# A change to a kernel

A Trainium2 kernel in Tile for eight cores. Each change is traced through the code before it is run; then its result is given, and at the end why.

## The inputs

From the reference program:

~~~python
kernel_name = 'mk_prb_d1_jaxref_r4_3e92ba'
~~~

The reference program's inputs, by name, type and shape, before any split over the cores:

~~~text
L0_attn_u: bfloat16 [16, 1024, 256]
L0_attn_in_proj_w: bfloat16 [1156, 256]
L0_attn_conv_w: bfloat16 [640, 4]
L0_attn_conv_b: bfloat16 [640]
L0_attn_dt_bias: bfloat16 [4]
L0_attn_A_log: bfloat16 [4]
L0_attn_D: bfloat16 [4]
L0_attn_x_norm_w: bfloat16 [256]
L0_attn_x_norm_b: bfloat16 [256]
L0_attn_rms_w: bfloat16 [512]
L0_attn_out_proj_w: bfloat16 [256, 512]
L0_ffn_w_gate: bfloat16 [704, 256]
L0_ffn_w_up: bfloat16 [704, 256]
L0_ffn_w_down: bfloat16 [256, 704]
~~~

## The kernel

This version passes the check below.

~~~python
import numpy as np
import ml_dtypes
from concourse import bass, mybir
AX = ("core_a", "core_b", "hbm")
BF = mybir.dt.bfloat16
F32 = mybir.dt.float32
U16 = mybir.dt.uint16
OP = mybir.AluOpType
AF = mybir.ActivationFunctionType
XL = mybir.AxisListType.X
GROUP = [list(range(8))]
def input_shard_spec():
    return {
        "L0_attn_u": (AX, None, None),
        "L0_attn_out_proj_w": (AX, None),
        "L0_ffn_w_gate": (AX, None),
        "L0_ffn_w_up": (AX, None),
        "L0_ffn_w_down": (AX, None),
    }
NT = 16
WA = 288
WB = 672
def kernel(tc, ins, outs):
    nc = tc.nc
    V, S, G, T_, SY = nc.vector, nc.scalar, nc.gpsimd, nc.tensor, nc.sync
    u_in = ins["L0_attn_u"]
    out = outs[0]
    ident_np = np.eye(128, dtype=ml_dtypes.bfloat16)
    tri_np = np.triu(np.ones((128, 128))).astype(ml_dtypes.bfloat16)
    sel_np = np.concatenate([np.eye(64), np.eye(64)], axis=0).astype(ml_dtypes.bfloat16)
    consts_dram = nc.inline_tensor(np.concatenate([ident_np, tri_np, sel_np], axis=1), name="consts_it")
    selE_np = np.repeat(sel_np.reshape(128, 2, 32).transpose(0, 2, 1), 64, axis=2).reshape(128, 32 * 128)
    selE_dram = nc.inline_tensor(np.ascontiguousarray(selE_np), name="selE_it")
    from contextlib import ExitStack
    with ExitStack() as es:
        cp = es.enter_context(tc.sbuf_pool(name="cp", bufs=1))
        early = es.enter_context(ExitStack())
        cp2 = es.enter_context(tc.sbuf_pool(name="cp2", bufs=1, side="right"))
        w1 = early.enter_context(tc.sbuf_pool(name="w1", bufs=1))
        wk = early.enter_context(tc.sbuf_pool(name="wke", bufs=2))
        pmm = es.enter_context(tc.psum_pool(name="pmm", bufs=2))
        pff = es.enter_context(tc.psum_pool(name="pff", bufs=2))
        ptp = es.enter_context(tc.psum_pool(name="ptp", bufs=1))
        py = es.enter_context(tc.psum_pool(name="py", bufs=1))
        pst = es.enter_context(tc.psum_pool(name="pst", bufs=1))
        pod = es.enter_context(tc.psum_pool(name="pod", bufs=1))
        S.preload_act_table_set("natural_log_exp_and_others")
        pid = nc.sync.partition_id()
        rowsA = w1.tile([128, 256], BF, name="rowsA")
        rowsB = w1.tile([20, 256], BF, name="rowsB")
        wip = ins["L0_attn_in_proj_w"]
        xt = cp.tile([128, NT, 256], BF, name="xt")
        SY.dma_start(out=rowsA[0:64, :], in_=wip[bass.ds(pid * 64, 64), :])
        SY.dma_start(out=rowsA[64:128, :], in_=wip[bass.ds(pid * 64 + 512, 64), :])
        SY.dma_start(out=rowsB[0:16, :], in_=wip[bass.ds(pid * 16 + 1024, 16), :])
        SY.dma_start(out=rowsB[16:20, :], in_=wip[1152:1156, :])
        consts = cp.tile([128, 320], BF, name="consts")
        S.dma_start(out=consts[:], in_=consts_dram[:, :])
        ident = consts[:, 0:128]
        tri = consts[:, 128:256]
        sel = consts[:, 256:320]
        groups = [(b, hf) for hf in range(2) for b in range(2)]
        for (b, hf) in groups:
            t0 = b * 8 + hf * 4
            S.dma_start(
                out=xt[:, t0:t0 + 4, :],
                in_=u_in[b, hf * 512:(hf + 1) * 512, :].rearrange("(t p) d -> p t d", p=128),
            )
        gu = w1.tile([88, 2, 256], BF, name="gu")
        SY.dma_start(out=gu[:, 0, :], in_=ins["L0_ffn_w_gate"][:, :])
        SY.dma_start(out=gu[:, 1, :], in_=ins["L0_ffn_w_up"][:, :])
        wd = w1.tile([32, 704], BF, name="wd")
        SY.dma_start(out=wd[:], in_=ins["L0_ffn_w_down"][:, :])
        wo = w1.tile([32, 512], BF, name="wo")
        SY.dma_start(out=wo[:], in_=ins["L0_attn_out_proj_w"][:, :])
        def bcast_rows(dram1d, n, name):
            t = w1.tile([128, n], BF, name=name + "_b")
            G.dma_start(out=t[:], in_=dram1d[:].partition_broadcast(128))
            return t
        vrow = w1.tile([1, 2, 256], BF, name="vrow")
        cbx = cp.tile([1, 512], BF, name="cbx")
        rmsw = w1.tile([128, 4], BF, name="rmsw")
        cwx = w1.tile([128, 4, 4], BF, name="cwx")
        cwbc = w1.tile([128, 2, 4], BF, name="cwbc")
        cbbc16 = w1.tile([128, 2], BF, name="cbbc16")
        with nc.allow_non_contiguous_dma("small parameter loads"):
            dtb = bcast_rows(ins["L0_attn_dt_bias"], 4, "dtb")
            alog = bcast_rows(ins["L0_attn_A_log"], 4, "alog")
            dsk = bcast_rows(ins["L0_attn_D"], 4, "dsk")
            cw = ins["L0_attn_conv_w"]
            cb = ins["L0_attn_conv_b"]
            G.dma_start(out=cwx[:], in_=cw[0:512, :].rearrange("(m p) k -> p m k", p=128))
            G.dma_start(out=cwbc[0:64, :, :], in_=cw[512:640, :].rearrange("(c p) k -> p c k", p=64))
            G.dma_start(out=cbbc16[0:64, :], in_=cb[512:640].rearrange("(c p) -> p c", p=64))
            G.dma_start(out=vrow[:, 0, :], in_=ins["L0_attn_x_norm_w"][:].unsqueeze(0))
            G.dma_start(out=vrow[:, 1, :], in_=ins["L0_attn_x_norm_b"][:].unsqueeze(0))
            G.dma_start(out=cbx[:], in_=cb[0:512].unsqueeze(0))
            G.dma_start(out=rmsw[:], in_=ins["L0_attn_rms_w"][:].rearrange("(c p) -> p c", p=128))
        selE = w1.tile([128, 4096], BF, name="selE")
        SY.dma_start(out=selE[:], in_=selE_dram[:, :])
        V.tensor_copy(cwbc[64:128, :, :], cwbc[0:64, :, :])
        V.tensor_copy(cbbc16[64:128, :], cbbc16[0:64, :])
        ones = cp.tile([128, 128], BF, name="ones")
        V.memset(ones[:], 1.0)
        wsend = cp.tile([128, WA], BF, name="wsend")
        wsend2 = cp.tile([128, WB], BF, name="wsend2")
        wz = cp.tile([128, 2, 8, 64], BF, name="wz")
        wx = cp.tile([128, 2, 8, 64], BF, name="wx")
        wbc = cp.tile([128, 2, 8, 16], BF, name="wbc")
        wb = cp.tile([128, 8, WB], BF, name="wb")
        mhalf = cp.tile([128, 4], F32, name="mhalf")
        G.memset(mhalf[:], -0.5)
        def rsqrt(ap, n, c):
            G.tensor_tensor(ap, ap, mhalf[0:n, 0:c], OP.pow)
        def rsqrt_act(ap, eps):
            S.activation(ap, ap, AF.Ln, bias=eps)
            S.activation(ap, ap, AF.Exp, scale=-0.5)
        junk = w1.tile([128, 512], BF, name="junk")
        ss = w1.tile([128, 3], F32, name="ss")
        rn = w1.tile([128, 3], F32, name="rn")
        S.activation(junk[:, 0:256], rowsA[:], AF.Square, accum_out=ss[:, 0:1])
        S.activation(junk[0:20, 0:256], rowsB[:], AF.Square, accum_out=ss[0:20, 1:2])
        S.activation(junk[0:32, :], wo[:], AF.Square, accum_out=ss[0:32, 2:3])
        wAs = w1.tile([128, 256], BF, name="wAs")
        wBs = w1.tile([20, 256], BF, name="wBs")
        for (n, c, src, dst) in ((128, 0, rowsA, wAs), (20, 1, rowsB, wBs)):
            V.tensor_scalar(rn[0:n, c:c + 1], ss[0:n, c:c + 1], 1e-12, None, OP.max)
            rsqrt_act(rn[0:n, c:c + 1], 0.0)
            V.tensor_scalar(dst[:].rearrange("p (i b) -> p b i", i=16),
                            src[:].rearrange("p (b i) -> p b i", i=16),
                            rn[0:n, c:c + 1], 1.0 / 16.0, OP.mult, OP.mult)
        wdt = cp.tile([128, 2, 4], BF, name="wdt")
        wsv = wsend[:].rearrange("p (k o) -> p k o", k=2)
        tpa = ptp.tile([128, 2, 256], BF, tag="tp", name="tpa")
        for k in range(2):
            T_.transpose(tpa[:, k, 0:128], wAs[:, k * 128:(k + 1) * 128], ident)
            T_.transpose(tpa[:, k, 128:148], wBs[:, k * 128:(k + 1) * 128], ident[0:20, 0:20])
        V.tensor_copy(wsv, tpa[:, :, 0:144])
        V.tensor_copy(wdt[:], tpa[:, :, 144:148])
        with tc.collective(replica_groups=GROUP, shared_outs=[wz[:], wx[:], wbc[:]], sems=1) as cc:
            n1 = 0
            for (dst, o0, o1) in ((wbc, 128, 144), (wx, 64, 128), (wz, 0, 64)):
                n1 += cc.remote_dma_broadcast_einops(dst[:], wsv[:, :, o0:o1], remote_sem=cc.sems[0],
                                                     repeat="R p k o -> S p k R o")
            cc.wait_inc(cc.sems[0], n1, acquire=[wz[:], wx[:], wbc[:]])
        vperm = w1.tile([1, 2, 256], BF, name="vperm")
        for j in range(2):
            V.tensor_copy(vperm[:, j, :].rearrange("p (i b) -> p b i", i=16),
                          vrow[:, j, :].rearrange("p (b i) -> p b i", i=16))
        pv = pst.tile([128, 512], F32, tag="st", name="pv")
        for j in range(2):
            for k in range(2):
                T_.matmul(pv[:, j * 2 + k:j * 2 + k + 1], lhsT=vperm[:, j, k * 128:(k + 1) * 128],
                          rhs=ones[0:1, 0:1], start=True, stop=True)
        xnwb = cp.tile([128, 4], F32, name="xnwb")
        V.tensor_copy(xnwb[:], pv[:, 0:4])
        cbbc = cp.tile([128, 2], F32, name="cbbc")
        V.tensor_copy(cbbc[:], cbbc16[:])
        aneg = cp.tile([128, 4], F32, name="aneg")
        S.activation(aneg[:], alog[:], AF.Exp)
        V.tensor_scalar(aneg[:], aneg[:], -1.0, None, OP.mult)
        dtbf = cp.tile([128, 4], F32, name="dtbf")
        V.tensor_copy(dtbf[:], dtb[:])
        uT = cp.tile([128, 2, 2048], BF, name="uT")
        xqT = cp.tile([128, 2, 2048], BF, name="xqT")
        xns = []
        for gi, (b, hf) in enumerate(groups):
            t0 = b * 8 + hf * 4
            st6 = wk.tile([128, 4, 6], F32, name="st6")
            mv = wk.tile([128, 4, 2], F32, name="mv")
            for j in range(4):
                V.bn_stats(st6[:, j, :], xt[:, t0 + j, :])
                V.bn_aggr(mv[:, j, :], st6[:, j, :])
            rs = wk.tile([128, 4, 1], F32, name="rs")
            V.tensor_scalar(rs[:], mv[:, :, 1:2], 1e-5, None, OP.add)
            rsqrt_act(rs[:, :, 0], 0.0)
            r2 = wk.tile([128, 4, 1], F32, name="r2")
            V.tensor_tensor(r2[:], mv[:, :, 1:2], rs[:], OP.mult)
            V.tensor_tensor(r2[:], r2[:], rs[:], OP.mult)
            V.tensor_scalar(r2[:], r2[:], 1e-5, None, OP.add)
            rsqrt_act(r2[:, :, 0], 0.0)
            xn = w1.tile([128, 4, 16, 16], BF, name=f"xn{gi}")
            xns.append(xn)
            un = wk.tile([128, 4, 256], BF, name="un")
            for j in range(4):
                V.tensor_scalar(xn[:, j, :, :].rearrange("p i b -> p b i"),
                                xt[:, t0 + j, :].rearrange("p (b i) -> p b i", i=16),
                                mv[:, j, 0:1], rs[:, j, :], OP.subtract, OP.mult)
                S.activation(un[:, j, :], xn[:, j, :, :].rearrange("p i b -> p (i b)"), AF.Copy, scale=r2[:, j, :])
            tok = slice(b * 1024 + hf * 512, b * 1024 + hf * 512 + 512)
            tp = pff.tile([128, 2, 512], BF, tag="ff", name="tpu")
            for k in range(2):
                for j in range(4):
                    T_.transpose(tp[:, k, j * 128:(j + 1) * 128], un[:, j, k * 128:(k + 1) * 128], ident)
                S.activation(uT[:, k, tok], tp[:, k, :], AF.Identity, bias=xnwb[:, 2 + k:3 + k], scale=xnwb[:, k:k + 1])
        dtp = pst.tile([128, 512], F32, tag="st", name="dtp")
        for T in range(NT):
            for k in range(2):
                T_.matmul(dtp[:, T * 4:T * 4 + 4], lhsT=uT[:, k, T * 128:(T + 1) * 128], rhs=wdt[:, k, :],
                          start=(k == 0), stop=(k == 1))
        v = w1.tile([128, 16, 4], F32, name="v")
        V.tensor_tensor(v[:], dtp[:, 0:64].rearrange("p (t h) -> p t h", h=4),
                        dtbf[:].unsqueeze(1).broadcast_to([128, 16, 4]), OP.add)
        e1 = w1.tile([128, 16, 4], F32, name="e1")
        V.scalar_tensor_tensor(e1[:], v[:], -1.0, v[:], OP.mult, OP.min)
        S.activation(e1[:], e1[:], AF.Exp)
        S.activation(e1[:], e1[:], AF.Ln, bias=1.0)
        dt = w1.tile([128, 16, 4], F32, name="dt")
        V.scalar_tensor_tensor(dt[:], v[:], 0.0, e1[:], OP.max, OP.add)
        dA = w1.tile([128, 16, 4], F32, name="dA")
        V.tensor_tensor(dA[:], dt[:], aneg[:].unsqueeze(1).broadcast_to([128, 16, 4]), OP.mult)
        hi = w1.tile([128, 64], BF, name="hi")
        lo = w1.tile([128, 64], BF, name="lo")
        dAf = dA[:].rearrange("p t h -> p (t h)")
        V.tensor_copy(hi[:], dAf)
        V.tensor_tensor(lo[:], dAf, hi[:], OP.subtract)
        lnd = w1.tile([128, 64], F32, name="lnd")
        V.tensor_scalar(lnd[:], dt[:].rearrange("p t h -> p (t h)"), 1e-37, None, OP.max)
        S.activation(lnd[:], lnd[:], AF.Ln)
        ct = pst.tile([128, 512], F32, tag="st", name="ct")
        for (c, lw) in ((0, tri), (64, ones[:])):
            T_.matmul(ct[:, c:c + 64], lhsT=lw, rhs=hi[:], start=True, stop=False)
            T_.matmul(ct[:, c:c + 64], lhsT=lw, rhs=lo[:], start=False, stop=True)
        nb = w1.tile([128, 64], F32, name="nb")
        V.tensor_tensor(nb[:], lnd[:], ct[:, 0:64], OP.subtract)
        split = w1.tile([128, 2, 128], BF, name="split")
        for (q, src) in ((0, ct[:, 0:64]), (1, nb[:])):
            V.tensor_copy(split[:, q, 0:64], src)
            V.tensor_tensor(split[:, q, 64:128], src, split[:, q, 0:64], OP.subtract)
        tps = ptp.tile([128, 2, 128], BF, tag="tp", name="tps")
        for q in range(2):
            T_.transpose(tps[:, q, :], split[:, q, :], ident)
        cnT = w1.tile([128, 2, 128], BF, name="cnT")
        V.tensor_copy(cnT[:], tps[:])
        we = w1.tile([128, 64], F32, name="we")
        V.tensor_tensor(we[:], nb[:], ct[:, 64:128], OP.add)
        wj = cp.tile([128, 64], F32, name="wj")
        S.activation(wj[:], we[:], AF.Exp)
        dec = w1.tile([128, 32], F32, name="dec")
        for b in range(2):
            S.activation(dec[b * 64:(b + 1) * 64, :], ct[b * 64:(b + 1) * 64, 64 + b * 32:96 + b * 32], AF.Exp)
        sdiag = cp.tile([128, 32, 128], BF, name="sdiag")
        for q in range(4):
            G.tensor_tensor(sdiag[:, q * 8:(q + 1) * 8, :], ident.unsqueeze(1).broadcast_to([128, 8, 128]),
                            dec[:, q * 8:(q + 1) * 8].unsqueeze(2).broadcast_to([128, 8, 128]), OP.mult)
        Et = cp.tile([128, 8, 512], BF, name="Et")
        Lt = cp.tile([128, NT, 512], BF, name="Lt")
        last_exp = None
        ring = [(py, "y"), (pod, "od"), (pst, "st")]
        rp = 0
        for t in range(8):
            for b in range(3):
                pool, tag = ring[rp % 3]
                rp += 1
                cbp = pool.tile([128, 512], F32, tag=tag, name="cbp")
                if b == 2:
                    for h in range(4):
                        T_.matmul(cbp[:, h * 128:(h + 1) * 128],
                                  lhsT=selE[:, (t * 4 + h) * 128:(t * 4 + h + 1) * 128], rhs=cnT[:, 0, :],
                                  start=True, stop=True)
                    last_exp = S.activation(Et[:, t, :], cbp[:], AF.Exp)
                    continue
                T = b * 8 + t
                for h in range(4):
                    c = T * 4 + h
                    hs = slice(h * 128, (h + 1) * 128)
                    T_.matmul(cbp[:, hs], lhsT=sel[:, c:c + 1].broadcast_to([128, 128]), rhs=cnT[:, 0, :],
                              start=True, stop=False)
                    T_.matmul(cbp[:, hs], lhsT=cnT[:, 1, :], rhs=sel[:, c:c + 1].broadcast_to([128, 128]),
                              start=False, stop=True)
                S.activation(Lt[:, T, :], cbp[:], AF.Exp)
                lv = Lt[:, T, :].rearrange("p (h i) -> p h i", h=4)
                G.affine_select(out=lv, in_=lv, pattern=[[0, 4], [1, 128]], compare_op=OP.is_ge, fill=0.0,
                                base=0, channel_multiplier=-1)
        def wquant(src3, n, nb, dst3, nm):
            am = w1.tile([n, nb], F32, name=nm + "_am")
            V.tensor_reduce(am[:], src3, XL, OP.max, apply_absolute_value=True)
            sc = w1.tile([n, nb], F32, name=nm + "_sc")
            V.tensor_scalar(sc[:], am[:], 1.0 / 6.0, 1e-12, OP.mult, OP.max)
            iv = w1.tile([n, nb], F32, name=nm + "_iv")
            V.reciprocal(iv[:], sc[:])
            V.tensor_scalar(iv[:], iv[:], 1.0 - 2.0 ** -21, None, OP.mult)
            scb = sc[:].unsqueeze(2).broadcast_to([n, nb, 16])
            a = w1.tile([n, nb, 16], F32, name=nm + "_a")
            V.tensor_tensor(a[:], src3, iv[:].unsqueeze(2).broadcast_to([n, nb, 16]), OP.mult)
            m = w1.tile([n, nb, 16], BF, name=nm + "_m")
            V.tensor_copy(m[:], a[:])
            mi = m[:].bitcast(U16)
            V.tensor_scalar(mi, mi, 0x7F80, None, OP.bitwise_and)
            V.tensor_scalar(m[:], m[:], 1.0, 96.0, OP.max, OP.mult)
            d = w1.tile([n, nb, 16], F32, name=nm + "_d")
            V.scalar_tensor_tensor(d[:], m[:], 65536.0, a[:], OP.mult, OP.subtract)
            V.scalar_tensor_tensor(d[:], m[:], 65536.0, d[:], OP.mult, OP.subtract)
            V.tensor_tensor(dst3, d[:], scb, OP.mult)
        guq = w1.tile([88, 2, 256], BF, name="guq")
        for g in range(2):
            wquant(gu[:, g, :].rearrange("p (b i) -> p b i", i=16), 88, 16,
                   guq[:, g, :].rearrange("p (i b) -> p b i", i=16), f"gq{g}")
        wdq = w1.tile([32, 16, 48], BF, name="wdq")
        G.memset(wdq[:], 0.0)
        wquant(wd[:].rearrange("p (b i) -> p b i", i=16), 32, 44,
               wdq[:, :, 0:44].rearrange("p i b -> p b i"), "dq")
        won = w1.tile([32, 512], BF, name="won")
        V.tensor_scalar(rn[0:32, 2:3], ss[0:32, 2:3], 1e-12, None, OP.max)
        rsqrt_act(rn[0:32, 2:3], 0.0)
        V.tensor_scalar(won[:], wo[:], rn[0:32, 2:3], None, OP.mult)
        tpb = ptp.tile([128, 4, 88], BF, tag="tp", name="tpb")
        for g in range(2):
            for k in range(2):
                T_.transpose(tpb[:, g * 2 + k, :], guq[:, g, k * 128:(k + 1) * 128], ident[0:88, 0:88])
        V.tensor_copy(wsend2[:, 0:352].rearrange("p (a n) -> p a n", n=88), tpb[:])
        tpc = ptp.tile([128, 10, 32], BF, tag="tp", name="tpc")
        wdqf = wdq[:].rearrange("p i b -> p (i b)")
        for c in range(4):
            T_.transpose(tpc[:, c, :], won[:, c * 128:(c + 1) * 128], ident[0:32, 0:32])
        for c in range(6):
            T_.transpose(tpc[:, 4 + c, :], wdqf[:, c * 128:(c + 1) * 128], ident[0:32, 0:32])
        V.tensor_tensor(wsend2[:, 352:480].rearrange("p (c n) -> p c n", n=32), tpc[:, 0:4, :],
                        rmsw[:].unsqueeze(2).broadcast_to([128, 4, 32]), OP.mult)
        V.tensor_copy(wsend2[:, 480:672].rearrange("p (c n) -> p c n", n=32), tpc[:, 4:10, :])
        with tc.collective(replica_groups=GROUP, shared_outs=[wb[:]], sems=1) as cc:
            n2 = cc.remote_dma_broadcast_einops(wb[:], wsend2[:], remote_sem=cc.sems[0], repeat="R p f -> S p R f")
            cc.wait_inc(cc.sems[0], n2, acquire=[wb[:]])
        def quant(src, nt, nb, dst, nm, last):
            tr = wk.tile([128, nt, 8, nb], BF, name=nm + "_tr")
            ab = wk.tile([128, nt, 16, nb], BF, name=nm + "_m")
            V.tensor_scalar(ab[:].bitcast(U16), src.bitcast(U16), 0x7FFF, None, OP.bitwise_and)
            V.tensor_tensor(tr[:], ab[:, :, 0:8, :], ab[:, :, 8:16, :], OP.max)
            V.tensor_tensor(tr[:, :, 0:4, :], tr[:, :, 0:4, :], tr[:, :, 4:8, :], OP.max)
            V.tensor_tensor(tr[:, :, 0:2, :], tr[:, :, 0:2, :], tr[:, :, 2:4, :], OP.max)
            sc = wk.tile([128, nt, 1, nb], BF, name=nm + "_sc")
            V.tensor_tensor(sc[:], tr[:, :, 0:1, :], tr[:, :, 1:2, :], OP.max)
            V.tensor_scalar(sc[:], sc[:], 1.0 / 6.0, 1e-12, OP.mult, OP.max)
            inv = wk.tile([128, nt, 1, nb], BF, name=nm + "_inv")
            with nc.allow_low_precision("bf16 scale"):
                V.reciprocal(inv[:], sc[:])
            a = wk.tile([128, nt, 16, nb], BF, name=nm + "_a")
            V.tensor_tensor(a[:], src, inv[:].broadcast_to([128, nt, 16, nb]), OP.mult)
            m = wk.tile([128, nt, 16, nb], BF, name=nm + "_m")
            V.tensor_scalar(m[:].bitcast(U16), a[:].bitcast(U16), 0x7F80, None, OP.bitwise_and)
            V.tensor_scalar(m[:], m[:], 1.0, 96.0, OP.max, OP.mult)
            V.tensor_tensor(a[:], m[:], a[:], OP.subtract)
            V.tensor_tensor(m[:], m[:], a[:], OP.subtract)
            last.tensor_tensor(dst, m[:], sc[:].broadcast_to([128, nt, 16, nb]), OP.mult)
        for gi, (b, hf) in enumerate(groups):
            xq = wk.tile([128, 4, 16, 16], BF, name="xq")
            quant(xns[gi][:], 4, 16, xq[:], "x", V)
            tok = slice(b * 1024 + hf * 512, b * 1024 + hf * 512 + 512)
            tp = ptp.tile([128, 2, 512], BF, tag="tp", name="tpq")
            for k in range(2):
                for j in range(4):
                    T_.transpose(tp[:, k, j * 128:(j + 1) * 128],
                                 xq[:, j, k * 8:(k + 1) * 8, :].rearrange("p i b -> p (i b)"), ident)
            S.copy(xqT[:, :, tok], tp[:])
        diagx = cp.tile([128, 16, 128], BF, name="diagx")
        diagbc = cp.tile([128, 8, 128], BF, name="diagbc")
        dI = cp.tile([128, 4, 128], BF, name="dI")
        for (dst, w, n) in ((diagx, cwx[:].rearrange("p m k -> p (m k)"), 16),
                            (diagbc, cwbc[:].rearrange("p m k -> p (m k)"), 8), (dI, dsk[:], 4)):
            G.tensor_tensor(dst[:], ident.unsqueeze(1).broadcast_to([128, n, 128]),
                            w.unsqueeze(2).broadcast_to([128, n, 128]), OP.mult)
        def after_exp(inst):
            tc.add_manual_dep(inst.ins, last_exp.ins.name,
                              mybir.DependencyInfo(mybir.DependencyClass.NoSync, mybir.DependencyReason.DATA),
                              reason="keep one activation table")
            return inst
        early.close()
        wk = es.enter_context(tc.sbuf_pool(name="wk", bufs=2, reuse_waits="tile"))
        px = [cp.tile([128, 4, 1027], BF, name=f"px{b}") for b in range(2)]
        pbc = cp.tile([128, 2, 1027], BF, name="pbc")
        for b in range(2):
            G.memset(px[b][:, :, 0:3], 0.0)
        G.memset(pbc[:, :, 0:3], 0.0)
        ctz = [cp.tile([128, 1024], BF, name=f"ctz{b}") for b in range(2)]
        bwz = [[cp.tile([128, 4, 128], BF, name=f"bwz{b}{i}") for i in range(2)] for b in range(2)]
        for b in range(2):
            G.memset(ctz[b][:], 0.0)
            for i in range(2):
                G.memset(bwz[b][i][:], 0.0)
        hdq = [cp.tile([128, 2, 16, 48], BF, name=f"hdq{i}") for i in range(2)]
        for i in range(2):
            G.memset(hdq[i][:], 0.0)
        osend = [cp.tile([128, 2, 256], BF, name=f"osend{c}") for c in range(2)]
        every = [cp.tile([128, 8, 512], BF, name=f"every{c}") for c in range(2)]
        sprev = None
        for hf in range(2):
            zs = []
            for b in range(2):
                tok = slice(b * 1024 + hf * 512, b * 1024 + hf * 512 + 512)
                loc = slice(3 + hf * 512, 3 + hf * 512 + 512)
                bc = pmm.tile([128, 512], F32, tag="mm", name="bcp")
                for k in range(2):
                    T_.matmul(bc[:], lhsT=wbc[:, k, :, :].rearrange("p r o -> p (r o)"), rhs=uT[:, k, tok], start=(k == 0), stop=(k == 1))
                for c in range(2):
                    S.copy(pbc[b * 64:(b + 1) * 64, c, loc], bc[c * 64:(c + 1) * 64, :])
                for m in range(4):
                    pp = pmm.tile([128, 512], F32, tag="mm", name="ppx")
                    for k in range(2):
                        T_.matmul(pp[:], lhsT=wx[:, k, 2 * m:2 * m + 2, :].rearrange("p r o -> p (r o)"), rhs=uT[:, k, tok],
                                  start=(k == 0), stop=(k == 1))
                    S.copy(px[b][:, m, loc], pp[:])
                z = wk.tile([128, 4, 512], BF, name=f"zs{b}")
                for m in range(4):
                    pp = pmm.tile([128, 512], F32, tag="mm", name="ppz")
                    for k in range(2):
                        T_.matmul(pp[:], lhsT=wz[:, k, 2 * m:2 * m + 2, :].rearrange("p r o -> p (r o)"), rhs=uT[:, k, tok],
                                  start=(k == 0), stop=(k == 1))
                    after_exp(S.activation(z[:, m, :], pp[:], AF.Silu))
                zs.append(z)
            bct = wk.tile([128, 512], BF, name="bct")
            for c in range(2):
                pp = pmm.tile([128, 512], F32, tag="mm", name="ppc")
                for k in range(4):
                    T_.matmul(pp[:], lhsT=diagbc[:, c * 4 + k, :], rhs=pbc[:, c, hf * 512 + k:hf * 512 + k + 512],
                              start=(k == 0), stop=(k == 3))
                if c == 0:
                    after_exp(S.activation(bct[:], pp[:], AF.Silu, bias=cbbc[:, 0:1]))
                else:
                    for b in range(2):
                        bs = slice(b * 64, b * 64 + 64)
                        after_exp(S.activation(ctz[b][bs, hf * 512:(hf + 1) * 512], pp[bs, :], AF.Silu,
                                               bias=cbbc[bs, 1:2]))
            for ts in range(4):
                t = hf * 4 + ts
                lt = slice(ts * 128, (ts + 1) * 128)
                xs = []
                for b in range(2):
                    xc = pmm.tile([128, 512], F32, tag="mm", name="xc")
                    for m in range(4):
                        T_.matmul(xc[:, m * 128:(m + 1) * 128], lhsT=ones[0:1, :], rhs=cbx[:, m * 128:(m + 1) * 128],
                                  start=True, stop=False)
                        for k in range(4):
                            T_.matmul(xc[:, m * 128:(m + 1) * 128],
                                      lhsT=px[b][:, m, t * 128 + k:t * 128 + k + 128],
                                      rhs=diagx[:, m * 4 + k, :], start=False, stop=(k == 3))
                    x_ = wk.tile([128, 512], BF, name=f"xs{b}")
                    after_exp(S.activation(x_[:], xc[:], AF.Silu))
                    xs.append(x_)
                btok = wk.tile([128, 128], BF, name="btok")
                tpB = ptp.tile([128, 128], BF, tag="tp", name="tpB")
                T_.transpose(tpB[:], bct[:, lt], ident)
                V.tensor_copy(btok[:], tpB[:])
                sc = pst.tile([128, 512], F32, tag="st", name="sc")
                scs = wk.tile([128, 256], BF, name="scs")
                for b in range(2):
                    T_.matmul(sc[:, b * 128:(b + 1) * 128], lhsT=bct[:, lt], rhs=ctz[b][:, t * 128:(t + 1) * 128],
                              start=True, stop=True)
                S.copy(scs[:], sc[:, 0:256])
                att = []
                for b in range(2):
                    a_ = wk.tile([128, 4, 128], BF, name=f"att{b}")
                    V.tensor_tensor(a_[:], scs[:, b * 128:(b + 1) * 128].unsqueeze(1).broadcast_to([128, 4, 128]),
                                    Lt[:, b * 8 + t, :].rearrange("p (h i) -> p h i", h=4), OP.mult)
                    att.append(a_)
                if t > 0:
                    cth = []
                    for b in range(2):
                        c_ = wk.tile([128, 4, 128], BF, name=f"cth{b}")
                        G.tensor_tensor(c_[:], ctz[b][:, t * 128:(t + 1) * 128].unsqueeze(1).broadcast_to([128, 4, 128]),
                                        Et[:, t, :].rearrange("p (h i) -> p h i", h=4), OP.mult)
                        cth.append(c_)
                if t < 7:
                    bw = []
                    for b in range(2):
                        T = b * 8 + t
                        w_ = bwz[b][t % 2]
                        G.tensor_tensor(w_[:, :, b * 64:(b + 1) * 64], btok[:, b * 64:(b + 1) * 64].unsqueeze(1).broadcast_to([128, 4, 64]),
                                        wj[:, T * 4:T * 4 + 4].unsqueeze(2).broadcast_to([128, 4, 64]), OP.mult)
                        bw.append(w_)
                gs = []
                rsq = pst.tile([128, 512], F32, tag="st", name="rsq")
                for b in range(2):
                    bs = slice(b * 64, b * 64 + 64)
                    y = py.tile([128, 512], F32, tag="y", name="y")
                    for h in range(4):
                        hs = slice(h * 128, (h + 1) * 128)
                        T_.matmul(y[:, hs], lhsT=xs[b][:, hs], rhs=att[b][:, h, :], start=True, stop=False)
                        T_.matmul(y[:, hs], lhsT=xs[b][:, hs], rhs=dI[:, h, :], start=False, stop=(t == 0))
                        if t > 0:
                            T_.matmul(y[:, hs], lhsT=sprev[:, hs], rhs=cth[b][:, h, :], start=False, stop=True)
                    g_ = wk.tile([128, 4, 128], BF, name=f"g{b}")
                    V.tensor_tensor(g_[:], y[:].rearrange("p (h i) -> p h i", h=4), zs[b][:, :, lt], OP.mult)
                    gs.append(g_)
                    gq = wk.tile([128, 4, 128], BF, name=f"gq{b}")
                    G.tensor_tensor(gq[:], g_[:], g_[:], OP.mult)
                    for h in range(4):
                        T_.matmul(rsq[:, b:b + 1], lhsT=gq[:, h, :], rhs=ones[:, 0:1], start=(h == 0), stop=(h == 3))
                rr = wk.tile([128, 2], F32, name="rr")
                V.tensor_scalar(rr[:], rsq[:, 0:2], 1.0 / 512.0, 1e-5, OP.mult, OP.add)
                rsqrt(rr[:], 128, 2)
                if t < 7:
                    sp = pst.tile([128, 512], F32, tag="st", name="sp")
                    for h in range(4):
                        hs = slice(h * 128, (h + 1) * 128)
                        if t > 0:
                            T_.matmul(sp[:, hs], lhsT=sdiag[:, t * 4 + h, :], rhs=sprev[:, hs], start=True, stop=False)
                        for b in range(2):
                            T_.matmul(sp[:, hs], lhsT=bw[b][:, h, :], rhs=xs[b][:, hs], start=(t == 0 and b == 0),
                                      stop=(b == 1))
                    sn = wk.tile([128, 512], BF, name="sn")
                    S.copy(sn[:], sp[:])
                    sprev = sn
                h16 = wk.tile([128, 2, 16, 44], BF, name="h16")
                for b in range(2):
                    ttok = slice(b * 1024 + t * 128, b * 1024 + t * 128 + 128)
                    for hh in range(2):
                        pg = pff.tile([128, 352], F32, tag="ff", name="pg")
                        pu = pff.tile([128, 352], F32, tag="ff", name="pu")
                        for (pt, off) in ((pg, 0), (pu, 176)):
                            for k in range(2):
                                T_.matmul(pt[:], lhsT=xqT[:, k, ttok],
                                          rhs=wb[:, hh * 4:(hh + 1) * 4, off + k * 88:off + k * 88 + 88],
                                          start=(k == 0), stop=(k == 1))
                        sg = wk.tile([128, 352], BF, name="sg")
                        after_exp(S.activation(sg[:], pg[:], AF.Silu))
                        V.tensor_tensor(h16[:, b, :, hh * 22:(hh + 1) * 22].rearrange("p i b -> p b i"),
                                        pu[:].rearrange("p (b i) -> p b i", i=16),
                                        sg[:].rearrange("p (b i) -> p b i", i=16), OP.mult)
                hq = hdq[t % 2]
                quant(h16[:], 2, 44, hq[:, :, :, 0:44], "h", G)
                for b in range(2):
                    T = b * 8 + t
                    hqf = hq[:, b, :, :].rearrange("p i b -> p (i b)")
                    tph = ptp.tile([128, 768], BF, tag="tp", name="tph")
                    for c in range(6):
                        T_.transpose(tph[:, c * 128:(c + 1) * 128], hqf[:, c * 128:(c + 1) * 128], ident)
                    hT = wk.tile([128, 768], BF, name="hT")
                    S.copy(hT[:], tph[:])
                    od = pod.tile([128, 512], F32, tag="od", name="od")
                    for h in range(4):
                        T_.matmul(od[:, 0:256], lhsT=gs[b][:, h, :],
                                  rhs=wb[:, :, 352 + h * 32:352 + (h + 1) * 32], start=(h == 0), stop=(h == 3))
                    for c in range(6):
                        T_.matmul(od[:, 256:512], lhsT=hT[:, c * 128:(c + 1) * 128],
                                  rhs=wb[:, :, 480 + c * 32:480 + (c + 1) * 32], start=(c == 0), stop=False)
                    T_.matmul(od[:, 256:512], lhsT=ident, rhs=xt[:, T, :], start=False, stop=True)
                    t1 = wk.tile([128, 256], F32, name="t1")
                    S.activation(t1[:], od[:, 0:256], AF.Copy, scale=rr[:, b:b + 1])
                    V.tensor_tensor(osend[t % 2][:, b, :], od[:, 256:512], t1[:], OP.add)
                ev = every[t % 2]
                with tc.collective(replica_groups=GROUP, shared_outs=[ev[:]], sems=1) as cc:
                    n = cc.remote_dma_broadcast_einops(ev[:], osend[t % 2][:].rearrange("p b f -> p (b f)"),
                                                       remote_sem=cc.sems[0], repeat="R p f -> S p R f")
                    cc.wait_inc(cc.sems[0], n, acquire=[ev[:]])
                SY.dma_start(out=out.rearrange("a (t p) f -> p t a f", p=128)[:, t, :, :],
                             in_=ev[:].rearrange("p r (b f) -> p (r b) f", b=2))
~~~

## The check

Each version is built for the chip and then run in the instruction-level simulator with its race detector on. The run must end, and the outputs must be finite and agree with the reference within bounds. A version can fail by a data race, a semaphore race, a deadlock, NaN or inf, wrong values, a read of memory that it has not written, or a refusal by the build. The simulator fills memory that was never written with NaN and refuses most reads of bytes that still belong to an earlier tile. Tile gives a tile its slot at its first write; tiles of one tag take their slots in the order in which the code first writes them, while other ready work may be reordered; a deadlock over slots is found when the kernel is built.

## Change 1, to the kernel above

~~~diff
--- before.py
+++ after.py
@@ -69,8 +69,8 @@
         gu = w1.tile([88, 2, 256], BF, name="gu")
         SY.dma_start(out=gu[:, 0, :], in_=ins["L0_ffn_w_gate"][:, :])
         SY.dma_start(out=gu[:, 1, :], in_=ins["L0_ffn_w_up"][:, :])
-        wd = w1.tile([32, 704], BF, name="wd")
-        SY.dma_start(out=wd[:], in_=ins["L0_ffn_w_down"][:, :])
+        wd = w1.tile([128, 176], BF, name="wd")
+        SY.dma_start(out=wd[:], in_=ins["L0_ffn_w_down"][:, :].rearrange("r (q f) -> (r q) f", q=4))
         wo = w1.tile([32, 512], BF, name="wo")
         SY.dma_start(out=wo[:], in_=ins["L0_attn_out_proj_w"][:, :])
         def bcast_rows(dram1d, n, name):
@@ -102,8 +102,8 @@
         V.tensor_copy(cbbc16[64:128, :], cbbc16[0:64, :])
         ones = cp.tile([128, 128], BF, name="ones")
         V.memset(ones[:], 1.0)
-        wsend = cp.tile([128, WA], BF, name="wsend")
-        wsend2 = cp.tile([128, WB], BF, name="wsend2")
+        wsend = w1.tile([128, WA], BF, name="wsend")
+        wsend2 = w1.tile([128, WB], BF, name="wsend2")
         wz = cp.tile([128, 2, 8, 64], BF, name="wz")
         wx = cp.tile([128, 2, 8, 64], BF, name="wx")
         wbc = cp.tile([128, 2, 8, 16], BF, name="wbc")
@@ -161,10 +161,15 @@
         V.tensor_scalar(aneg[:], aneg[:], -1.0, None, OP.mult)
         dtbf = cp.tile([128, 4], F32, name="dtbf")
         V.tensor_copy(dtbf[:], dtb[:])
+        px = [cp.tile([128, 4, 1027], BF, name=f"px{b}") for b in range(2)]
+        pbc = cp.tile([128, 2, 1027], BF, name="pbc")
+        for b in range(2):
+            G.memset(px[b][:, :, 0:3], 0.0)
+        G.memset(pbc[:, :, 0:3], 0.0)
         uT = cp.tile([128, 2, 2048], BF, name="uT")
         xqT = cp.tile([128, 2, 2048], BF, name="xqT")
         xns = []
-        for gi, (b, hf) in enumerate(groups):
+        def layernorm(gi, b, hf):
             t0 = b * 8 + hf * 4
             st6 = wk.tile([128, 4, 6], F32, name="st6")
             mv = wk.tile([128, 4, 2], F32, name="mv")
@@ -179,20 +184,45 @@
             V.tensor_tensor(r2[:], r2[:], rs[:], OP.mult)
             V.tensor_scalar(r2[:], r2[:], 1e-5, None, OP.add)
             rsqrt_act(r2[:, :, 0], 0.0)
-            xn = w1.tile([128, 4, 16, 16], BF, name=f"xn{gi}")
+            xn = (w1, cp)[gi // 2].tile([128, 4, 16, 16], BF, name=f"xn{gi}")
             xns.append(xn)
-            un = wk.tile([128, 4, 256], BF, name="un")
+            rd = wk.tile([128, 4, 128], BF, name="rd")
+            G.tensor_tensor(rd[:], ident.unsqueeze(1).broadcast_to([128, 4, 128]),
+                            r2[:].broadcast_to([128, 4, 128]), OP.mult)
             for j in range(4):
                 V.tensor_scalar(xn[:, j, :, :].rearrange("p i b -> p b i"),
                                 xt[:, t0 + j, :].rearrange("p (b i) -> p b i", i=16),
                                 mv[:, j, 0:1], rs[:, j, :], OP.subtract, OP.mult)
-                S.activation(un[:, j, :], xn[:, j, :, :].rearrange("p i b -> p (i b)"), AF.Copy, scale=r2[:, j, :])
             tok = slice(b * 1024 + hf * 512, b * 1024 + hf * 512 + 512)
-            tp = pff.tile([128, 2, 512], BF, tag="ff", name="tpu")
             for k in range(2):
+                tp = pff.tile([128, 512], F32, tag="ff", name="tpu")
                 for j in range(4):
-                    T_.transpose(tp[:, k, j * 128:(j + 1) * 128], un[:, j, k * 128:(k + 1) * 128], ident)
-                S.activation(uT[:, k, tok], tp[:, k, :], AF.Identity, bias=xnwb[:, 2 + k:3 + k], scale=xnwb[:, k:k + 1])
+                    T_.matmul(tp[:, j * 128:(j + 1) * 128],
+                              lhsT=xn[:, j, k * 8:(k + 1) * 8, :].rearrange("p i b -> p (i b)"),
+                              rhs=rd[:, j, :], start=True, stop=True)
+                S.activation(uT[:, k, tok], tp[:], AF.Identity, bias=xnwb[:, 2 + k:3 + k], scale=xnwb[:, k:k + 1])
+        def project(b, hf):
+            tok = slice(b * 1024 + hf * 512, b * 1024 + hf * 512 + 512)
+            loc = slice(3 + hf * 512, 3 + hf * 512 + 512)
+            bc = pmm.tile([128, 512], F32, tag="mm", name="bcp")
+            for k in range(2):
+                T_.matmul(bc[:], lhsT=wbc[:, k, :, :].rearrange("p r o -> p (r o)"), rhs=uT[:, k, tok],
+                          start=(k == 0), stop=(k == 1))
+            for c in range(2):
+                S.copy(pbc[b * 64:(b + 1) * 64, c, loc], bc[c * 64:(c + 1) * 64, :])
+            for m in range(4):
+                pp = pmm.tile([128, 512], F32, tag="mm", name="ppx")
+                for k in range(2):
+                    T_.matmul(pp[:], lhsT=wx[:, k, 2 * m:2 * m + 2, :].rearrange("p r o -> p (r o)"), rhs=uT[:, k, tok],
+                              start=(k == 0), stop=(k == 1))
+                S.copy(px[b][:, m, loc], pp[:])
+        with tc.manual_schedule(engines={mybir.EngineType.PE}):
+            layernorm(0, 0, 0)
+            layernorm(1, 1, 0)
+            project(0, 0)
+            layernorm(2, 0, 1)
+            project(1, 0)
+            layernorm(3, 1, 1)
         dtp = pst.tile([128, 512], F32, tag="st", name="dtp")
         for T in range(NT):
             for k in range(2):
@@ -292,22 +322,25 @@
             V.scalar_tensor_tensor(d[:], m[:], 65536.0, a[:], OP.mult, OP.subtract)
             V.scalar_tensor_tensor(d[:], m[:], 65536.0, d[:], OP.mult, OP.subtract)
             V.tensor_tensor(dst3, d[:], scb, OP.mult)
-        guq = w1.tile([88, 2, 256], BF, name="guq")
-        for g in range(2):
-            wquant(gu[:, g, :].rearrange("p (b i) -> p b i", i=16), 88, 16,
-                   guq[:, g, :].rearrange("p (i b) -> p b i", i=16), f"gq{g}")
+        guq = w1.tile([88, 32, 16], BF, name="guq")
+        wquant(gu[:].rearrange("p g (b i) -> p (g b) i", i=16), 88, 32, guq[:], "gq")
         wdq = w1.tile([32, 16, 48], BF, name="wdq")
         G.memset(wdq[:], 0.0)
-        wquant(wd[:].rearrange("p (b i) -> p b i", i=16), 32, 44,
-               wdq[:, :, 0:44].rearrange("p i b -> p b i"), "dq")
+        wdf = w1.tile([128, 11, 16], BF, name="wdf")
+        wquant(wd[:].rearrange("p (b i) -> p b i", i=16), 128, 11, wdf[:], "dq")
+        wdr = w1.tile([32, 44, 16], BF, name="wdr")
+        SY.dma_start(out=wdr[:], in_=wdf[:].rearrange("p b i -> p (b i)"))
+        V.tensor_copy(wdq[:, :, 0:44], wdr[:].rearrange("p b i -> p i b"))
         won = w1.tile([32, 512], BF, name="won")
         V.tensor_scalar(rn[0:32, 2:3], ss[0:32, 2:3], 1e-12, None, OP.max)
         rsqrt_act(rn[0:32, 2:3], 0.0)
         V.tensor_scalar(won[:], wo[:], rn[0:32, 2:3], None, OP.mult)
+        guqp = w1.tile([88, 2, 256], BF, name="guqp")
+        G.tensor_copy(guqp[:].rearrange("p g (i b) -> p g b i", i=16), guq[:].rearrange("p (g b) i -> p g b i", g=2))
         tpb = ptp.tile([128, 4, 88], BF, tag="tp", name="tpb")
         for g in range(2):
             for k in range(2):
-                T_.transpose(tpb[:, g * 2 + k, :], guq[:, g, k * 128:(k + 1) * 128], ident[0:88, 0:88])
+                T_.transpose(tpb[:, g * 2 + k, :], guqp[:, g, k * 128:(k + 1) * 128], ident[0:88, 0:88])
         V.tensor_copy(wsend2[:, 0:352].rearrange("p (a n) -> p a n", n=88), tpb[:])
         tpc = ptp.tile([128, 10, 32], BF, tag="tp", name="tpc")
         wdqf = wdq[:].rearrange("p i b -> p (i b)")
@@ -321,30 +354,46 @@
         with tc.collective(replica_groups=GROUP, shared_outs=[wb[:]], sems=1) as cc:
             n2 = cc.remote_dma_broadcast_einops(wb[:], wsend2[:], remote_sem=cc.sems[0], repeat="R p f -> S p R f")
             cc.wait_inc(cc.sems[0], n2, acquire=[wb[:]])
-        def quant(src, nt, nb, dst, nm, last):
-            tr = wk.tile([128, nt, 8, nb], BF, name=nm + "_tr")
-            ab = wk.tile([128, nt, 16, nb], BF, name=nm + "_m")
-            V.tensor_scalar(ab[:].bitcast(U16), src.bitcast(U16), 0x7FFF, None, OP.bitwise_and)
-            V.tensor_tensor(tr[:], ab[:, :, 0:8, :], ab[:, :, 8:16, :], OP.max)
+        def qtile(nm, nt, ni, nb):
+            t = wk.tile([128, 88 * ni], BF, name=nm)
+            return t[:, 0:nt * ni * nb].rearrange("p (t i b) -> p t i b", t=nt, i=ni)
+        def quant(src, nt, nb, dst, last):
+            tr = qtile("q_tr", nt, 8, nb)
+            ab = qtile("q_m", nt, 16, nb)
+            V.tensor_scalar(ab.bitcast(U16), src.bitcast(U16), 0x7FFF, None, OP.bitwise_and)
+            V.tensor_tensor(tr, ab[:, :, 0:8, :], ab[:, :, 8:16, :], OP.max)
             V.tensor_tensor(tr[:, :, 0:4, :], tr[:, :, 0:4, :], tr[:, :, 4:8, :], OP.max)
             V.tensor_tensor(tr[:, :, 0:2, :], tr[:, :, 0:2, :], tr[:, :, 2:4, :], OP.max)
-            sc = wk.tile([128, nt, 1, nb], BF, name=nm + "_sc")
-            V.tensor_tensor(sc[:], tr[:, :, 0:1, :], tr[:, :, 1:2, :], OP.max)
-            V.tensor_scalar(sc[:], sc[:], 1.0 / 6.0, 1e-12, OP.mult, OP.max)
-            inv = wk.tile([128, nt, 1, nb], BF, name=nm + "_inv")
+            sc = qtile("q_sc", nt, 1, nb)
+            V.tensor_tensor(sc, tr[:, :, 0:1, :], tr[:, :, 1:2, :], OP.max)
+            V.tensor_scalar(sc, sc, 1.0 / 6.0, 1e-12, OP.mult, OP.max)
+            inv = qtile("q_inv", nt, 1, nb)
             with nc.allow_low_precision("bf16 scale"):
-                V.reciprocal(inv[:], sc[:])
-            a = wk.tile([128, nt, 16, nb], BF, name=nm + "_a")
-            V.tensor_tensor(a[:], src, inv[:].broadcast_to([128, nt, 16, nb]), OP.mult)
-            m = wk.tile([128, nt, 16, nb], BF, name=nm + "_m")
-            V.tensor_scalar(m[:].bitcast(U16), a[:].bitcast(U16), 0x7F80, None, OP.bitwise_and)
-            V.tensor_scalar(m[:], m[:], 1.0, 96.0, OP.max, OP.mult)
-            V.tensor_tensor(a[:], m[:], a[:], OP.subtract)
-            V.tensor_tensor(m[:], m[:], a[:], OP.subtract)
-            last.tensor_tensor(dst, m[:], sc[:].broadcast_to([128, nt, 16, nb]), OP.mult)
-        for gi, (b, hf) in enumerate(groups):
-            xq = wk.tile([128, 4, 16, 16], BF, name="xq")
-            quant(xns[gi][:], 4, 16, xq[:], "x", V)
+                V.reciprocal(inv, sc)
+            a = qtile("q_a", nt, 16, nb)
+            V.tensor_tensor(a, src, inv.broadcast_to([128, nt, 16, nb]), OP.mult)
+            m = qtile("q_m", nt, 16, nb)
+            V.tensor_scalar(m.bitcast(U16), a.bitcast(U16), 0x7F80, None, OP.bitwise_and)
+            V.tensor_scalar(m, m, 1.0, 96.0, OP.max, OP.mult)
+            V.tensor_tensor(a, m, a, OP.subtract)
+            V.tensor_tensor(m, m, a, OP.subtract)
+            last.tensor_tensor(dst, m, sc.broadcast_to([128, nt, 16, nb]), OP.mult)
+        diagx = cp.tile([128, 16, 128], BF, name="diagx")
+        diagbc = cp.tile([128, 8, 128], BF, name="diagbc")
+        dI = cp.tile([128, 4, 128], BF, name="dI")
+        for (dst, w, n) in ((diagx, cwx[:].rearrange("p m k -> p (m k)"), 16),
+                            (diagbc, cwbc[:].rearrange("p m k -> p (m k)"), 8), (dI, dsk[:], 4)):
+            for q in range(0, n, 4):
+                G.tensor_tensor(dst[:, q:q + 4, :], ident.unsqueeze(1).broadcast_to([128, 4, 128]),
+                                w[:, q:q + 4].unsqueeze(2).broadcast_to([128, 4, 128]), OP.mult)
+        def after_exp(inst):
+            tc.add_manual_dep(inst.ins, last_exp.ins.name,
+                              mybir.DependencyInfo(mybir.DependencyClass.NoSync, mybir.DependencyReason.DATA),
+                              reason="keep one activation table")
+            return inst
+        def quant_x(gi, b, hf):
+            xq = wk.tile([128, 4, 16, 16], BF, name="xq", bufs=1)
+            quant(xns[gi][:], 4, 16, xq[:], V)
             tok = slice(b * 1024 + hf * 512, b * 1024 + hf * 512 + 512)
             tp = ptp.tile([128, 2, 512], BF, tag="tp", name="tpq")
             for k in range(2):
@@ -352,25 +401,8 @@
                     T_.transpose(tp[:, k, j * 128:(j + 1) * 128],
                                  xq[:, j, k * 8:(k + 1) * 8, :].rearrange("p i b -> p (i b)"), ident)
             S.copy(xqT[:, :, tok], tp[:])
-        diagx = cp.tile([128, 16, 128], BF, name="diagx")
-        diagbc = cp.tile([128, 8, 128], BF, name="diagbc")
-        dI = cp.tile([128, 4, 128], BF, name="dI")
-        for (dst, w, n) in ((diagx, cwx[:].rearrange("p m k -> p (m k)"), 16),
-                            (diagbc, cwbc[:].rearrange("p m k -> p (m k)"), 8), (dI, dsk[:], 4)):
-            G.tensor_tensor(dst[:], ident.unsqueeze(1).broadcast_to([128, n, 128]),
-                            w.unsqueeze(2).broadcast_to([128, n, 128]), OP.mult)
-        def after_exp(inst):
-            tc.add_manual_dep(inst.ins, last_exp.ins.name,
-                              mybir.DependencyInfo(mybir.DependencyClass.NoSync, mybir.DependencyReason.DATA),
-                              reason="keep one activation table")
-            return inst
         early.close()
         wk = es.enter_context(tc.sbuf_pool(name="wk", bufs=2, reuse_waits="tile"))
-        px = [cp.tile([128, 4, 1027], BF, name=f"px{b}") for b in range(2)]
-        pbc = cp.tile([128, 2, 1027], BF, name="pbc")
-        for b in range(2):
-            G.memset(px[b][:, :, 0:3], 0.0)
-        G.memset(pbc[:, :, 0:3], 0.0)
         ctz = [cp.tile([128, 1024], BF, name=f"ctz{b}") for b in range(2)]
         bwz = [[cp.tile([128, 4, 128], BF, name=f"bwz{b}{i}") for i in range(2)] for b in range(2)]
         for b in range(2):
@@ -383,22 +415,15 @@
         osend = [cp.tile([128, 2, 256], BF, name=f"osend{c}") for c in range(2)]
         every = [cp.tile([128, 8, 512], BF, name=f"every{c}") for c in range(2)]
         sprev = None
+        quant_x(0, 0, 0)
+        quant_x(1, 1, 0)
         for hf in range(2):
             zs = []
+            if hf == 1:
+                for b in range(2):
+                    project(b, 1)
             for b in range(2):
                 tok = slice(b * 1024 + hf * 512, b * 1024 + hf * 512 + 512)
-                loc = slice(3 + hf * 512, 3 + hf * 512 + 512)
-                bc = pmm.tile([128, 512], F32, tag="mm", name="bcp")
-                for k in range(2):
-                    T_.matmul(bc[:], lhsT=wbc[:, k, :, :].rearrange("p r o -> p (r o)"), rhs=uT[:, k, tok], start=(k == 0), stop=(k == 1))
-                for c in range(2):
-                    S.copy(pbc[b * 64:(b + 1) * 64, c, loc], bc[c * 64:(c + 1) * 64, :])
-                for m in range(4):
-                    pp = pmm.tile([128, 512], F32, tag="mm", name="ppx")
-                    for k in range(2):
-                        T_.matmul(pp[:], lhsT=wx[:, k, 2 * m:2 * m + 2, :].rearrange("p r o -> p (r o)"), rhs=uT[:, k, tok],
-                                  start=(k == 0), stop=(k == 1))
-                    S.copy(px[b][:, m, loc], pp[:])
                 z = wk.tile([128, 4, 512], BF, name=f"zs{b}")
                 for m in range(4):
                     pp = pmm.tile([128, 512], F32, tag="mm", name="ppz")
@@ -500,6 +525,8 @@
                     sn = wk.tile([128, 512], BF, name="sn")
                     S.copy(sn[:], sp[:])
                     sprev = sn
+                if t in (1, 2):
+                    quant_x(1 + t, t - 1, 1)
                 h16 = wk.tile([128, 2, 16, 44], BF, name="h16")
                 for b in range(2):
                     ttok = slice(b * 1024 + t * 128, b * 1024 + t * 128 + 128)
@@ -517,7 +544,7 @@
                                         pu[:].rearrange("p (b i) -> p b i", i=16),
                                         sg[:].rearrange("p (b i) -> p b i", i=16), OP.mult)
                 hq = hdq[t % 2]
-                quant(h16[:], 2, 44, hq[:, :, :, 0:44], "h", G)
+                quant(h16[:], 2, 44, hq[:, :, :, 0:44], G)
                 for b in range(2):
                     T = b * 8 + t
                     hqf = hq[:, b, :, :].rearrange("p i b -> p (i b)")
~~~

### Trace

1. Hunks in order.
 - `wd` becomes [128, 176], loaded through `(r q) f`.
 - `wsend`, `wsend2` move from `cp` to `w1`.
 - `px`, `pbc` and their memsets move up.
 - The layernorm loop becomes `layernorm`. `xn0`, `xn1` sit in `w1`, `xn2`, `xn3` in `cp`. The scaled copy `un` plus transpose becomes a matmul against `rd`, with an F32 `tpu` of tag `ff`.
 - `project` takes the x and BC projections (tag `mm`). Five calls for layernorm and half 0 run inside `manual_schedule` for PE.
 - `wquant` runs once for gate and up, and on 128 partitions for `wd`. New: `wdf`, `wdr` (a DMA), `guqp` (a GpSimd copy).
 - `quant` uses shared tags `q_*` through `qtile`. The diagonals are built four at a time. `quant_x` is called after `early.close()` and at t = 1, 2.

2. `wd`. The shard is 32 rows of 704. With q=4, row r gives partitions 4r..4r+3 of 176, which is 11 blocks of 16, so no block is split. `wquant(..., 128, 11, wdf[:], "dq")` fits [128, 11, 16]. The DMA to `wdr` pairs a source of 128·176 = 22528 elements with a destination of 32·704 = 22528, both in row order, so destination row r receives partitions 4r..4r+3. The partition step is in dim 0 on both sides, as the Trainium skill's SBUF page requires. The shapes are unequal in form; no printed line says whether the builder asks for equal shapes. `V.tensor_copy(wdq[:, :, 0:44], ...)` then has [32, 16, 44] on both sides; columns 44..47 keep the memset zero.

3. Gate and up. `guq` [88, 32, 16] is indexed (g b), i. `guqp` is viewed as p g b i from "(i b)", giving the i-major layout that `guq` had before. The transposes read `guqp[:, g, k*128:...]` on 88 partitions. GpSimd touches SBUF only here. The former layout is restored.

4. New uT path. Does the matmul give the same values? out[d, tok] = Σ xn[t, d]·rd[t, tok], and `rd` is `ident` times `r2` broadcast, so out = xn[tok, d]·r2[tok]. Both operands are BF. `xn[:, j, k*8:(k+1)*8, :]` is 128 contiguous columns. The output is F32, 512 columns, 2 KiB, one bank. Each of the four column slices is a single `start=True, stop=True` matmul, so a later clear of the bank's bits harms no open sum. The bf16 rounding falls on `r2` rather than on the product, a comparable error.

5. PE order in `manual_schedule`: layernorm 0, layernorm 1, project(0,0), layernorm 2, project(1,0), layernorm 3. Can PE stall for ever? project(0,0) reads `wbc` and `wx`, filled by the first collective. That collective needs `wsend`, from `tpa`, whose transposes are coded earlier and outside the block, and no PE work in the block feeds it. project(0,0) reads `uT` of (0,0), made by layernorm 0; project(1,0) reads that of layernorm 1. `ff` and `mm` have two slots each, drained by ScalarE, which depends on nothing later. The order is acyclic.

6. px ranges. Half 0 writes columns 3..514. The conv at t=3 with k=3 reads 387..514, and the `pbc` read with k=3 reads 3..514. Columns 0..2 come from the memsets. Half 1 writes 515..1026 through `project(b, 1)` before the conv of t=4, which reads from 512. Every read has a writer.

7. `qtile`. The tile is 88·ni wide. For x, nt·nb = 4·16 = 64; for h, 2·44 = 88. Both fit. `ab` and `m` are two allocations of `q_m` with two slots; the third allocation waits for the first `ab`, last read at the second `q_tr` step. That wait closes without a cycle. `xq` with bufs=1 waits only for the previous `tpq` transposes.

8. xqT. Half 0 tokens come from `quant_x(0, 0, 0)` and `quant_x(1, 1, 0)`. At t=1 the call is `quant_x(2, 0, 1)`, at t=2 `quant_x(3, 1, 1)`. First use of tokens 512.. of a batch is at t=4. Values are there in time, and dependency tracking orders the rest.

9. Pool lifetime, the serious question. `xns[0]` and `xns[1]` are in `w1`, and `early.close()` precedes `quant_x(0, 0, 0)`. Do those reads meet bytes given to the new `wk`? Tile makes a release per tile that depends on all accessors, so the late reads count, and a `wk` tile over `xn0` must wait for them. That is safe unless a `wk` tile that quant_x itself writes overlaps `xn0`, which would be a slot cycle.

10. Bytes, if both pools start at one base and lay tags in code order. `w1` before `xn0`: rowsA 512, rowsB 512, gu 1024, wd 352, wo 1024, vrow 1024, four small tiles 128, three broadcasts 96, selE 8192, wsend 576, wsend2 1344, junk 1024, ss and rn 64, wAs 512, wBs 512, vperm 1024: 17920. The tags of quant_x: q_tr 2·1408 = 2816, q_m 2·2816 = 5632, q_sc 384, q_inv 384, q_a 5632, xq 2048: 16896. These end below 17920, so no tile that quant_x writes lies on `xn0` or `xn1`. The `zs` tiles that follow do, and merely wait for VectorE work that needs no `zs`. No cycle on this layout, though the base and order are not in the printed lines.

11. The other pair is in `cp`, and is read at t=1 and t=2 when `wk` is full; `cp` stays open. This split fits the reasoning of step 10: early readers may outlive `w1`, late ones may not. Whether the builder refuses an access after a pool closes is not shown.

12. Remaining places. `wsend` and `wsend2` are read by collectives coded before the close. `diagx` slices q:q+4 cover 16, 8 and 4. `wk` inside the nested functions resolves to the new pool at the call. Space: `cp` gains 4096 for two `xn` and loses 1920; early `wk` loses `un` and the old quant tiles.

13. Weighing. Values, ranges and PSUM use hold. The riskiest access is `quant(xns[gi][:], 4, 16, xq[:], V)` for gi 0 and 1 after `early.close()`; the release that depends on all accessors orders it, and the byte sums leave no cycle. The leading forecast is a pass; if it breaks, it breaks at that closed pool, as a refusal or a slot deadlock.

Verdict before the run: it passes the check (chance of passing: 57 in 100).

### Result

The version deadlocked.

~~~text
concourse.bass_interp.DeadlockException: Deadlock detected!
Tile ppz_917 (needed by I-918, InstMatmult from kernel.py::431) is waiting for a slot of tag 'mm' of pool 'pmm' (bufs=2); all of that tag's slots are held by ppz_909, ppz_913.
If the tiles on a line above must be live at the same time, raise bufs= for their tag or give some of them another tag.
Core 0, ins I-824, BassTilePoolBoundary (release boundary of pool w1) from kernel.py::404 deadlocked waiting for instruction I-851, InstTensorScalarPtr from kernel.py::363 to complete in instruction I-824
Core 0, ins I-824, BassTilePoolBoundary (release boundary of pool w1) from kernel.py::404 deadlocked waiting for instruction I-881, InstTensorScalarPtr from kernel.py::363 to complete in instruction I-824
Core 0, ins I-824, BassTilePoolBoundary (release boundary of pool w1) from kernel.py::404 deadlocked waiting for instruction I-861, InstTensorTensor from kernel.py::374 to complete in instruction I-824
Core 0, ins I-824, BassTilePoolBoundary (release boundary of pool w1) from kernel.py::404 deadlocked waiting for instruction I-891, InstTensorTensor from kernel.py::374 to complete in instruction I-824
Core 0, ins I-824, BassTilePoolBoundary (release boundary of pool w1) from kernel.py::404 deadlocked waiting for instruction I-3009, BassTileRelease from test.py::544 to start in instruction I-824
Core 0, ins I-824, BassTilePoolBoundary (release boundary of pool w1) from kernel.py::404 deadlocked waiting for instruction I-3017, BassTileRelease from test.py::544 to start in instruction I-824
Core 0, ins I-825, BassTilePoolBoundary (alloc boundary of pool wk) from kernel.py::405 deadlocked waiting for instruction I-824, BassTilePoolBoundary (release boundary of pool w1) from kernel.py::404 to start in instruction I-825
Core 0, ins I-851, InstTensorScalarPtr from kernel.py::363 deadlocked waiting for instruction I-825, BassTilePoolBoundary (alloc boundary of pool wk) from kernel.py::405 to complete in instruction I-851
[cut]
~~~

## Trying a fix

I-824 is the release boundary of `w1` at `early.close()`. It waits for I-851 and I-881 (line 363, the first read of `src` in `quant`) and for I-861 and I-891 (line 374, the second): the two `quant_x` calls coded after the close read `xns[0]` and `xns[1]`, placed in `w1`. I-851 writes a `wk` tile and waits for I-825, the alloc boundary of `wk`, which waits for I-824. The boundary closes the cycle whatever the byte layout of step 10. `ppz_909` and `ppz_913` likely only follow, their Silu writing `zs` in `wk`. The message is cut. Both reads must precede the close. Moving these tiles to `cp` would bring `cp` plus late `wk` to about 215000 bytes, above 208 KiB, so the calls move; `xn2` and `xn3` already sit in `cp`.

~~~diff
--- before.py
+++ after.py
@@ -402,4 +402,6 @@
                                  xq[:, j, k * 8:(k + 1) * 8, :].rearrange("p i b -> p (i b)"), ident)
             S.copy(xqT[:, :, tok], tp[:])
+        quant_x(0, 0, 0)
+        quant_x(1, 1, 0)
         early.close()
         wk = es.enter_context(tc.sbuf_pool(name="wk", bufs=2, reuse_waits="tile"))
@@ -416,6 +418,4 @@
         every = [cp.tile([128, 8, 512], BF, name=f"every{c}") for c in range(2)]
         sprev = None
-        quant_x(0, 0, 0)
-        quant_x(1, 1, 0)
         for hf in range(2):
             zs = []
~~~

The first two `quant_x` calls now take their tiles from the early `wk`, so no accessor of `w1` needs the later pool. The early pools grow by 16896 bytes to about 58400, beside about 139700 for `cp`: within 208 KiB. The order of the `tp` tiles is unchanged. Left are faults the deadlock may have hidden: the `wdf` to `wdr` copy with unequal shapes, or bf16 rounding of `rd`. Neither looks likely to fail. Chance of passing: 84 in 100.

The patched version passed the check.

The pass confirms that the two calls after the close caused the deadlock, and that the unequal shapes of `wdf` and `wdr` are accepted; the patched version was not run on a chip. The patch cures the fault, giving up the late place of two `quant_x` calls. "Both reads must precede the close" is too strong: `xn0` and `xn1` could leave `w1` if about 2400 bytes were freed elsewhere. That the `mm` slots only follow was a guess.

## Why change 1 failed

The message shows the rule at work in this build: the pool `wk`, opened after the close, waits for the release boundary of the whole of `w1`, although it is opened with `reuse_waits="tile"`, and a first write into `wk` waits for that. Before the change the four `quant` calls that read `xns` stood ahead of `early.close()` and wrote tiles of the early `wk`, so no reader of `w1` needed the later one.

On a chip. The build stops while the instructions are being ordered, so no program exists and nothing reaches a chip.

The trace in hindsight. Step 9 found the place and quoted the order, then assumed that a `wk` tile waits only for the `w1` tiles whose bytes it overlaps. Step 10 added bytes on that assumption and closed with "No cycle on this layout", though it admitted that base and order were unseen. Its figures hold as sums (17920 and 16896) but decide nothing, and its remark that the `zs` tiles "merely wait" fails too: they wait behind the same boundary.

Step 11 took the `w1`/`cp` split as sound for early readers; being read before t=1 is not being read before the close.

Step 13 did name this access as the riskiest and a slot deadlock as one way to break, but its reason for a pass, that the byte sums leave no cycle, is false. The shapes that step 2 left open were accepted in the patched version. Two slips did not matter: step 1 counts five calls in `manual_schedule`, but there are six, as step 5 lists; and step 7 puts the last read of `ab` at the second `q_tr` step, but only the first instruction that writes `tr` reads `ab`.

To carry over. When a change moves a computation past the close of its pool, look for an instruction that reads a tile of the closed pool and either writes a tile of the pool opened after it or depends on an instruction that does. In this build the new pool waited for the release boundary of the old one, and that boundary waited for the reads coded after the close, so a tile on disjoint bytes would have had to wait too.
